# A change to a kernel

A Trainium2 kernel in raw Bass. Each change is traced through the code before it is run; then its result is given, and at the end why.

## The inputs

From the reference program:

~~~python
kernel_name = 'mk_gnn_preln_d4_gnn_r16_606a63'
~~~

The reference program's inputs, by name, type and shape:

~~~text
x: float32 [3125, 64]
src: int32 [100000]
dst: int32 [100000]
edge_type_8: int32 [100000]
edge_weight: float32 [100000]
edge_weight_n2: float32 [100000]
L0_gnn_W: float32 [64, 64]
L0_gnn_b: float32 [64]
L0_gnn_deg_coeff: float32 [2]
L0_gnn_coeff_param: float32 [3]
L0_gnn_scale_param: float32 [1]
L1_gnn_W_self: float32 [64, 64]
L1_gnn_b_self: float32 [64]
L1_gnn_W: float32 [8, 64, 64]
L1_gnn_att_src: float32 [8, 64]
L1_gnn_att_dst: float32 [8, 64]
L1_gnn_bias: float32 [8, 64]
L2_gnn_We1: float32 [128, 128]
L2_gnn_be1: float32 [128]
L2_gnn_We2: float32 [128, 1]
L2_gnn_be2: float32 [1]
L2_gnn_Wn1: float32 [192, 128]
L2_gnn_bn1: float32 [128]
L2_gnn_Wn2: float32 [128, 64]
L2_gnn_bn2: float32 [64]
L3_gnn_W_l: float32 [64, 256]
L3_gnn_b_l: float32 [256]
L3_gnn_W_r: float32 [64, 256]
L3_gnn_b_r: float32 [256]
L3_gnn_att: float32 [4, 64]
L3_gnn_bias_gat: float32 [64]
L3_gnn_gamma1: float32 [64]
L3_gnn_beta1: float32 [64]
L3_gnn_W1: float32 [64, 256]
L3_gnn_b1: float32 [256]
L3_gnn_W2: float32 [256, 64]
L3_gnn_b2: float32 [64]
L3_gnn_gamma2: float32 [64]
L3_gnn_beta2: float32 [64]
~~~

## The kernel

This version passes the check below. Parts that the changes do not touch are left out, as marked.

~~~python
from contextlib import ExitStack
import concourse.bass as bass
from concourse import mybir
ALU = mybir.AluOpType
ACT = mybir.ActivationFunctionType
AX = mybir.AxisListType
F32 = mybir.dt.float32
I32 = mybir.dt.int32
BF16 = mybir.dt.bfloat16
P = 128
N = 3125
NT = 25
NP = P * NT
NV = N // NT
E = 100000
K = 8
T = 784
EP = P * T
EL = E - (P - 1) * T
NG = T // K
LOOPS = NG // 2
D = 64
R = 8
H = 4
HD = H * D
HID = 128
FF = 256
NB = 5
NBATCH = NT // NB
# ... lines 30 to 34 left out
GW, NW = W // K, T // W
# ... lines 36 to 41 left out
FILL = [NT, NT + 1] + list(range(NT)) + list(range(NT + 2, NT + T // PB))
EARLY = 4
LATE = (22, 23)
ORDER = sorted(range(NT + T // PB), key=lambda t: (t + 1) / NT if t < NT else (t - NT + 1) / (T // PB))
UNITS = T // 4
W2 = HID + D
W3 = HD + H
# ... lines 49 to 56 stand in the diff
    def __init__(self, engine):
        self.engine, self.count = engine, {}
    def done(self, instruction, semaphore):
        self.count[semaphore.name] = self.count.get(semaphore.name, 0) + 1
        instruction.then_inc(semaphore, 1)
        self.engine.wait_ge(semaphore, self.count[semaphore.name])
class Beats:
    def __init__(self, engine, semaphore, each):
        self.engine, self.semaphore, self.each, self.g, self.k = engine, semaphore, each, 0, each
    def group(self, g):
        assert self.k == self.each, (self.semaphore.name, self.k)
        self.g, self.k = g, 0
    def add(self, instruction):
        instruction.then_inc(self.semaphore, 1)
        self.k += 1
    def wait(self, back=0):
        value = self.g * self.each + (self.k - back)
        if not isinstance(value, int) or value > 0:
            self.engine.wait_ge(self.semaphore, value)
    def done(self, instruction):
        self.add(instruction)
        self.wait()
# ... lines 79 to 84 left out
def quads(engine, body, apart=0):
    for g in range(6):
        body(g, g % 4, (g // 4, g // 2))
    with engine.Fori(0, (NG - 6 - apart) // 4) as i:
        for u in range(4):
            body(i * 4 + (6 + u), (6 + u) % 4, (i + (6 + u) // 4, i * 2 + (6 + u) // 2))
    for g in range(NG - apart, NG):
        body(g, g % 4, (g // 4, g // 2))
# ... lines 93 to 102 left out
def gnn_program(nc, x, src, dst, etype, adj_v, deg_v, w0, b0, deg_coeff, coeff_param, scale_param,
# ... lines 104 to 106 left out
    with ExitStack() as ctx:
        def sb(name, shape, dt=F32):
            return ctx.enter_context(nc.sbuf_tensor(name, shape, dt))
        def sem(name):
            return ctx.enter_context(nc.semaphore(name))
# ... lines 112 to 115 left out
        tab2, tab3 = dram("tab2", [NP, W2]), dram("tab3", [NP, W3])
        put1 = dram("put1", [EP + NP, 2 * R])
        put2, put3 = dram("put2", [EP + NP, HID]), dram("put3", [EP + NP, W3])
        rows1, rows2, rows3 = dram("rows1", [NP, 2 * R]), dram("rows2", [NP, HID]), dram("rows3", [NP, W3])
        spill1, spill3 = dram("spill1", [EP, D]), dram("spill3", [EP, HD])
# ... lines 121 to 123 left out
        meta = sb("meta", [P, NG, M_W], I32)
        ring = sb("ring", [P, GW, M_W], I32)
# ... lines 126 to 128 left out
        ns = sb("ns", [P, T])
# ... lines 130 to 133 left out
        score_sb = sb("score", [P, NP])
        hst_c = score_sb[:, 0:NB * D].rearrange("p (j c) -> p j c", c=D)
        hT_c = score_sb[:, NB * D:NB * D + BC].rearrange("p (j n) -> p j n", n=P)
        score = score_sb[:, 0:H * T].rearrange("p (h t) -> p h t", t=T)
# ... lines 138 to 145 left out
        xn, hn, agg = (sb(n, [P, NT, D]) for n in ("xn", "hn", "agg"))
# ... lines 147 to 174 left out
        arena = sb("arena", [P, AREA])
        psum = ctx.enter_context(nc.psum_tensor("psum", [P, 8, 512], F32))
        def area(at, *shape):
            n = 1
            for s in shape:
                n *= s
            assert at + n <= AREA
            v = arena[:, at:at + n]
            if len(shape) == 2:
                v = v.rearrange("p (a b) -> p a b", b=shape[1])
            if len(shape) == 3:
                v = v.rearrange("p (a b c) -> p a b c", b=shape[1], c=shape[2])
            return v
# ... lines 188 to 191 left out
        def bank(b, n=1):
            return psum[:, b:b + n, :].rearrange("p a b -> p (a b)")
        names = [("b0", D, b0), ("b_self", D, b_self), ("bias_rel", R * D, bias_rel), ("be1", HID, be1),
                 ("we2", HID, we2), ("bn2", D, bn2), ("b_l", HD, b_l), ("b_r", HD, b_r), ("att", HD, att),
# ... lines 196 to 213 left out
        words0 = arena[:, 26200:26200 + NG * 2 * K].bitcast(I32).rearrange("p (g w) -> p g w", w=2 * K)
        due_late = arena[0:1, 25200:25200 + GW * P].bitcast(I32).rearrange("o (u p) -> o u p", p=P)
        words0f = area(26200, NG, 2 * K)
# ... lines 217 to 232 left out
        hn_all = hn[:, :, :].rearrange("p i c -> p (i c)")
        piece_rows = hn_all[:, 0:PIECES * P].rearrange("p (w a c) -> p w a c", a=2, c=D)
        total0 = agg[:, :, :].rearrange("p i c -> p (i c)")
        g1, ds = quad(25200, D), area(12600, T, 2 * R)
        alpha1 = score[:, 0, :]
# ... lines 238 to 243 left out
        agg_all = agg[:, :, :].rearrange("p i c -> p (i c)")
# ... lines 245 to 254 left out
        red1 = area(4700, NB, D)
        tb2 = area(0, NB, W2)
        bn_rows = area(1000, NT, HID)
        g2, z2, hold2 = quad(0, W2), quad(6200, HID), area(10300, HID)
        pr2, e2, m2, st2 = area(10500, K, HID), area(11600, 4, K), pair(11700, D), pair(12800, 2 * D)
        agg2 = area(17100, NT, 2 * D)
        mst2, mT2, hidT2 = area(20300, NB, 2 * D), area(21000, BC), area(21700, BC)
# ... lines 262 to 268 stand in the diff
        hid3 = area(1700, 2, BC)
        red3 = area(3100, NB, D)
        bnv = area(3500, 6, D)
        x_in, blocks_in, edges_in, params_in = sem("x_in"), sem("blocks_in"), sem("edges_in"), sem("params_in")
        zero0_out, zero_out, zero3_out = sem("zero0_out"), sem("zero_out"), sem("zero3_out")
        cleared = [sem(f"cleared{s}") for s in range(4)]
        ends_in, fill_due_set = sem("ends_in"), sem("fill_due_set")
# ... lines 276 to 281 left out
        got = [sem(f"got{s}") for s in range(4)]
        kept = [sem(f"kept{s}") for s in range(4)]
# ... lines 284 to 290 left out
        rows_up = sem("rows_up")
        result_out = sem("result_out")
        padded, zeroed, consts = sem("padded"), sem("zeroed"), sem("consts")
        vec, turns = sem("vec"), sem("turns")
# ... lines 295 to 299 left out
        mixed_a, taken_a = sem("mixed_a"), sem("taken_a")
# ... lines 301 to 306 left out
        blocks_set, columns_up, spread0, alike_set, gained, taken0, apart = (
            sem(n) for n in ("blocks_set", "columns_up", "spread0", "alike_set", "gained", "taken0", "apart"))
        squared, norms_up, piece_up, piece_set, turned0, due_set = (
            sem(n) for n in ("squared", "norms_up", "piece_up", "piece_set", "turned0", "due_set"))
        similar, signs, bent, weighted, work0, summed0, sums_taken = (
            sem(n) for n in ("similar", "signs", "bent", "weighted", "work0", "summed0", "sums_taken"))
        made1, filled1, weights_set = sem("made1"), sem("filled1"), sem("weights_set")
# ... lines 314 to 320 stand in the diff
        soft_in, soft_exp = sem("soft_in"), sem("soft_exp")
        c_tail, c_turn, c_scan, c_back, c_in = (sem(n) for n in ("c_tail", "c_turn", "c_scan", "c_back", "c_in"))
        result_set = sem("result_set")
        ZEROS = 7 + 2 * NW
        def need(engine, semaphore, value):
            if not isinstance(value, int) or value > 0:
                engine.wait_ge(semaphore, value)
        def groups_at(s):
            return (NG - s + 3) // 4
        def after(n, s):
            return {1: 0, "2": 1, "3a": 2, 3: 3}[n] * groups_at(s) - (0 if n == 1 else 1)
        def last1(g):
            return isinstance(g, int) and g >= NG - 4
        def past(n, s):
            return {"1a": 0, "2": 1, "3a": 2}[n] * groups_at(s)
        def late(j, n):
            return not isinstance(j, int) or j >= n
        def before_of(g, s, uses, back=1):
            if isinstance(g, int):
                return (g - back) // 4, (g - back) // 2
            return uses[0] - (1 if s < back else 0), uses[1] - (back + 1 - s % 2) // 2
# ... lines 342 to 367 left out
        def group_rows(table, g, groups=1):
            return table[0:EP, :].rearrange(by_edge, t=T)[:, bass.ds(g * K, groups * K), :]
        def states_before(n, s):
            return groups_at(s) * (n if s % 2 == 0 else min(n, 2))
        def clear(engine, table, count, width, semaphore):
            engine.dma_start(table.rearrange("p (n w) -> p n w", w=width),
                             over(zero[:, 0:width].unsqueeze(1), P, count, width)).then_inc(semaphore, 16)
        def clear_columns(engine, table, at, columns, parts, semaphore):
            engine.dma_start(table[0:EP, :].rearrange(by_edge, t=T)[:, bass.ds(at, columns), :].rearrange("p t c -> p (t c)").rearrange("p (n w) -> p n w", n=parts),
                             over(zero[:, 0:columns * table.shape[1] // parts].unsqueeze(1), P, parts, columns * table.shape[1] // parts)).then_inc(semaphore, 16)
# ... lines 378 to 381 left out
        def last_block_load(engine, tile, array):
# ... lines 383 to 386 left out
            engine.dma_start(tile[rest:rest + 1, (PIECES - 1) * P:(PIECES - 1) * P + E % P], array[whole + rest * P:E].unsqueeze(0)).then_inc(blocks_in, 16)
        block = ctx.enter_context(nc.Block())
        @block.sync
        def _(sp):
# ... lines 391 to 395 left out
            with nc.allow_non_contiguous_dma(reason="the last edge of each early window"):
                sp.dma_start(ends_w[0:1, :], dst[W * P - 1:EARLY * W * P:W * P].unsqueeze(0)).then_inc(ends_in, 16)
            def edge_load(tile, array):
                for lo, hi in ((0, SPREAD), (SPREAD, P - 1)):
                    sp.dma_start(tile[lo:hi, 0:T], array[lo * T:hi * T].rearrange("(p t) -> p t", t=T)).then_inc(edges_in, 16)
                sp.dma_start(tile[P - 1:P, 0:EL], array[EP - T:E].unsqueeze(0)).then_inc(edges_in, 16)
            def edge_loads():
                sp.wait_ge(padded, 8)
                edge_load(ints[:, 1:T + 1], dst)
                with nc.allow_non_contiguous_dma(reason="one neighbour of each partition's edges"):
                    sp.dma_start(ints[1:P, 0:1], dst[T - 1::T].unsqueeze(1)).then_inc(edges_in, 16)
                    sp.dma_start(ints[0:P - 1, T + 1:T + 2], dst[T::T].unsqueeze(1)).then_inc(edges_in, 16)
# ... lines 408 to 422 left out
            def ring_load(n, g, s, *used):
                for semaphore, value in used:
                    need(sp, semaphore, value)
                sp.dma_start(ring[:, s, :], meta[:, bass.ds(g, 1), :].rearrange("p a w -> p (a w)")).then_inc(ring_in[s], 16)
            def clear_window(w):
                clear_columns(sp, put1, w * W, W, 1, zero_out)
                clear_columns(sp, put2, w * W, W, GW, zero_out)
# ... lines 430 to 462 left out
            def spill1a(g, s, use):
                sp.wait_ge(got[s], use * 16 * K + 16 * K)
                sp.dma_start(group_rows(spill1, g), g1[:, s, :, :]).then_inc(kept[s], 16)
            def load1a(g, s, uses):
                if late(g, 4):
                    ring_load("1a", g, s, (got[s], uses[0] * 16 * K))
                if late(g, 3) and not last1(g - 3):
                    spill1a(g - 3, (s - 3) % 4, before_of(g, s, uses, 3)[0])
            quads(sp, load1a, apart=4)
            def table2(b):
                sp.wait_ge(taken, 15 + b + 1)
                sp.wait_ge(rows_up, b + 1)
                sp.sem_inc(turns, 1)
                sp.dma_start(tab2.rearrange(by_node, i=NT)[:, bass.ds(b * NB, NB), :], tb2).then_inc(tab_out, 16)
                at = bass.ds(b * NB, NB)
                sp.dma_start(rows2.rearrange(by_node, i=NT)[:, at, :], bn_rows[:, at, :]).then_inc(rows_out, 16)
            for b in range(NBATCH):
# ... lines 480 to 496 stand in the diff
                sp.wait_ge(taken_a, 10 + 3 * b + 3)
                sp.wait_ge(rows_up, NBATCH + 2 * b + 2)
                sp.sem_inc(turns, 1)
                sp.dma_start(tab3.rearrange(by_node, i=NT)[:, bass.ds(b * NB, NB), :], tb3[:, bass.ds(b * NB, NB), :]).then_inc(tab_out, 16)
                at = bass.ds(b * NB, NB)
                sp.dma_start(rows3.rearrange(by_node, i=NT)[:, at, :], xr_rows[:, at, :]).then_inc(rows_out, 16)
            for b in range(NBATCH):
                table3(b)
# ... lines 505 to 511 stand in the diff
                    sp.wait_ge(made3b, g - 3)
                sp.dma_start(gc3[:, s, :, :], group_rows(spill3, g)).then_inc(loaded[s], 16)
            for s in range(4):
                sp.wait_ge(kept[s], 16 * (2 * groups_at(s) - 1))
            sp.wait_ge(scored, NG)
            quads(sp, load3c)
# ... lines 518 to 522 left out
        def _(pool):
# ... lines 524 to 526 left out
            tally.done(pool.affine_select(out=ident[:, :], in_=ident[:, :], compare_op=ALU.not_equal, fill=1.0, base=0,
                                          pattern=[[-1, P]], channel_multiplier=1), consts)
            tally.done(pool.affine_select(out=lower[:, :], in_=ones[:, :], compare_op=ALU.is_gt, fill=0.0, base=0,
                                          pattern=[[-1, P]], channel_multiplier=1), consts)
            tally.done(pool.affine_select(out=upper[:, :], in_=ones[:, :], compare_op=ALU.is_gt, fill=0.0, base=0,
                                          pattern=[[1, P]], channel_multiplier=-1), consts)
            tally.done(pool.affine_select(out=valid[:, :], in_=ones[:, :], compare_op=ALU.is_ge, fill=0.0, base=NV - 1,
# ... lines 534 to 547 left out
            def ready(*waits):
                for semaphore, value in waits:
                    need(pool, semaphore, value)
                pool.sem_inc(turns, 1)
            def put(n, table, rows, batch=None):
                for i in range(NT) if batch is None else range(batch * NB, batch * NB + NB):
                    pool.indirect_dma_start(out=table[:, :], out_offset=bass.IndirectOffsetOnAxis(ap=zidx[:, i:i + 1], axis=0),
                                            in_=rows[:, i, :], in_offset=None).then_inc(put_out, 16)
            def hold(n, table, rows, index=dst0[:, 0:1]):
                pool.indirect_dma_start(out=rows, out_offset=None, in_=table[:, :],
                                        in_offset=bass.IndirectOffsetOnAxis(ap=index, axis=0)).then_inc(hold_in, 16)
            def gather(n, table, rows, word, h):
                for k in range(K):
# ... lines 561 to 566 stand in the diff
                pool.indirect_dma_start(out=rows, out_offset=None, in_=table[:, :], in_offset=last).then_inc(open_moved, 16)
                ready((ended, use))
                pool.indirect_dma_start(out=table[:, :], out_offset=last, in_=rows, in_offset=None).then_inc(open_moved, 16)
                ready((open_moved, 32 * n))
            def collect_batches(table, index, rows, landed, batches=range(NBATCH)):
                for i in range(batches[0] * NB, batches[-1] * NB + NB):
                    pool.indirect_dma_start(out=rows[:, i, :], out_offset=None, in_=table[:, :],
                                            in_offset=bass.IndirectOffsetOnAxis(ap=index[:, i:i + 1], axis=0)).then_inc(landed[i // NB], 16)
            def collect(n, table, index, rows, before=None):
                for i in range(NT):
                    if before is not None and i and i % NB == 0:
                        ready((agg_in, 16 * (before + i)))
                    pool.indirect_dma_start(out=rows[:, i, :], out_offset=None, in_=table[:, :],
                                            in_offset=bass.IndirectOffsetOnAxis(ap=index[:, i:i + 1], axis=0)).then_inc(agg_in, 16)
            def add0(w):
                if w:
                    ready((apart, w * 2 + 2 * GW + 2))
                for u in range(GW):
                    if w == 0:
                        ready((apart, u * 2 + 3))
# ... lines 587 to 589 left out
                    for k in range(K):
                        pool.indirect_dma_start(out=weights0[:, :], out_offset=bass.IndirectOffsetOnAxis(ap=words0[:, g, k:k + 1], axis=0),
                                                in_=words0f[:, g, K + k:K + k + 1], in_offset=None).then_inc(added[u], 16)
# ... lines 593 to 610 left out
            def gather1(g, s, uses):
                ready((ring_in[s], uses[0] * 16 + 16), *(((kept[s], uses[0] * 16),) if late(g, 4) else ()))
                gather("1a", tab1, g1, M_REL, s)
            quads(pool, gather1)
# ... lines 615 to 618 left out
            collect_batches(state1, eidx, agg, arrived)
            for b in range(NBATCH):
                ready((rows_up, b + 1), (taken, 15 + b + 1))
                put(2, put2, bn_rows, b)
            ready((rows_out, 16 * (1 + NBATCH)), (tab_out, 16 * (1 + 2 * NBATCH)), (put_out, 16 * 2 * NT))
            hold(2, rows2, hold2)
            def gather2(g, s, uses):
                ready((ring_in[s], (uses[0] + past("2", s)) * 16 + 16),
                      *(((summed2, g - 3), (made2, g - 3)) if not isinstance(g, int) or g >= 4 else ()))
                gather("2", tab2, g2, M_SRC, s)
            quads(pool, gather2)
            whole_segments(2, state2, 2, open_sum[:, 0:2 * D])
            collect_batches(state2, eidx, agg2, arrived)
            for b in range(NBATCH):
                ready((taken_a, 10 + 3 * b + 3), (rows_up, NBATCH + 2 * b + 2), *(((zero3_out, 16 * NG),) if b == 0 else ()))
                put(3, put3, xr_rows, b)
            ready((rows_out, 16 * (1 + 2 * NBATCH)), (tab_out, 16 * (1 + 3 * NBATCH)), (put_out, 16 * 3 * NT))
# ... lines 636 to 644 stand in the diff
                for k in range(KD, K):
                    message = pool.tensor_tensor(y3[:, s % 2, k, :].rearrange("p (h c) -> p h c", c=D),
                                                 gc3[:, s, k, 0:HD].rearrange("p (h c) -> p h c", c=D),
                                                 over(score[:, :, bass.ds(g * K, K)][:, :, k:k + 1], P, H, D), ALU.mult)
                message.then_inc(made3b, 1)
            quads(pool, messages3)
            whole_segments(3, state3, 4, open_sum[:, 0:D])
            collect(3, state3, eidx, agg)
        PARAMS = 16 * (7 + 5 + len(row_loads) + 5)
        @block.scalar
        def _(act):
# ... lines 656 to 670 left out
            for table in (state1, state2, state3):
                act.dma_start(table[EP:EP + P, :], zero[:, 0:table.shape[1]]).then_inc(zero_out, 16)
                act.dma_start(table[EP + P:, :], zero[0:1, 0:table.shape[1]]).then_inc(zero_out, 16)
# ... lines 674 to 687 left out
            with nc.allow_non_contiguous_dma(reason="bias columns"):
                act.dma_start(colb[:, 0:1], bn1.unsqueeze(1)).then_inc(params_in, 16)
                act.dma_start(colb[:, 1:3], b_f1.rearrange("(a p) -> p a", a=2)).then_inc(params_in, 16)
                for half in range(2):
                    act.dma_start(colb[half * D:(half + 1) * D, 3:4], b0.unsqueeze(1)).then_inc(params_in, 16)
# ... lines 693 to 695 left out
            def deviation_of(use, b):
                act.wait_ge(root_in, use + 1)
                at = bass.ds(b * NB, NB)
                act.activation(lnv[:, 2, at], lnv[:, 1, at], ACT.Sqrt, bias=sc[:, 13:14], scale=1.0 / D).then_inc(root_out, 1)
            def lift(s, b, read=None):
                act.wait_ge(turned, 5 * s + b + 1)
                if read is None or isinstance(b, int) and b == 0:
# ... lines 703 to 730 left out
            def pick1(u, h):
# ... lines 732 to 734 left out
                if late(u, 2):
# ... lines 736 to 747 left out
            def load1c(g, s, uses):
                act.wait_ge(kept[s], uses[0] * 16 + 16)
# ... lines 750 to 752 left out
            def messages1(g, s, use, again):
                rows = g1 if last1(g) else gc1
                if last1(g):
                    act.wait_ge(got[s], 16 * K * groups_at(s))
                else:
                    act.wait_ge(loaded[s], use * 16 + 16)
                if again:
                    act.wait_ge(filled1, (g - 3) * K + 1)
                    act.wait_ge(states_out[s], use * 16)
# ... lines 762 to 782 left out
            def keep_states(use, work, run, table, rows, g, s, uses):
# ... lines 784 to 787 left out
                act.dma_start(group_rows(table, g, 2), rows[:, s:s + 2, :, :].rearrange("p a k d -> p (a k) d")).then_inc(states_out[s], 16)
            def pass_sums(use, work, run, reset, table, rows):
                def marks_and_states(g, s, uses):
# ... lines 791 to 795 left out
                    act.activation(reset[:, s:s + 2, :, 1:K], over(marks.unsqueeze(2), P, 2, D, K - 1), ACT.Copy).then_inc(resets, 1)
                    if late(g, 2):
                        keep_states(use, work, run, table, rows, g - 2, (s - 2) % 4, before_of(g, s, uses, 2))
                act.wait_ge(weights_set, use + 1)
# ... lines 800 to 802 left out
            def ends2(b):
# ... lines 804 to 807 left out
                act.activation(tb2[:, 2:4, 0:HID], halves[:, :, 0:HID], ACT.Copy).then_inc(rows_up, 1)
# ... lines 809 to 842 left out
            def rows3_of(b):
                for n, j in enumerate(ACT3):
# ... lines 845 to 847 left out
                    act.activation(xr_rows[:, i, 0:HD], sides[:, HD:2 * HD], ACT.Copy).then_inc(rows_up, 1)
# ... lines 849 to 861 left out
            def keep3a(g, s, uses):
                act.wait_ge(got[s], (uses[0] + past("3a", s)) * 16 * K + 16 * K)
                act.dma_start(group_rows(spill3, g), g3[:, s, :, 0:HD]).then_inc(kept[s], 16)
            quads(act, keep3a)
            for s in range(4):
                act.wait_ge(kept[s], 16 * (2 * groups_at(s) - 1))
            for r in range(H):
                act.wait_ge(soft_in, 3 + r + 1)
                act.activation(score[:, r, :], score[:, r, :], ACT.Exp).then_inc(soft_exp, 1)
# ... lines 871 to 883 left out
        def _(pe):
            pe.wait_ge(consts, 8)
            def turn_blocks(first, last, use):
                for n, rows in ((0, keyt), (1, baset)):
                    pe.wait_ge(blocks_set, use * 2 + n + 1)
# ... lines 889 to 892 left out
            pe.wait_ge(apart, 1)
# ... lines 894 to 915 left out
            pe.wait_ge(apart, 2 * GW + 2)
# ... lines 917 to 941 left out
            def spread(column, b, at):
                return pe.matmul(bank(b)[:, at:at + P], lhsT=over(column, P, P), rhs=ident[:, :], start=True, stop=True)
            def carry(use, tail, width):
                pe.wait_ge(c_tail, use + 1)
                pe.transpose(bank(0)[0:width, 0:P], tail, ident[:, :]).then_inc(c_turn, 1)
                pe.wait_ge(c_scan, use + 1)
# ... lines 948 to 981 left out
            spread(flags[:, 0:1], 2, 0).then_inc(spread_up, 1)
            spread(flags[:, 1:2], 2, P).then_inc(spread_up, 1)
# ... lines 984 to 1044 left out
            def sift1(u, h):
                pe.wait_ge(hot1, u + 1)
                if late(u, 2):
# ... lines 1048 to 1053 left out
            def source_scores(u, h):
                spread1_of(u, h)
                if late(u, 1):
# ... lines 1057 to 1063 left out
            carry(4, y1[:, (NG - 1) % 4, K - 1, :], D)
            pe.wait_ge(c_in, 5)
            products(2, lambda b: mix(2, b, wrel_all, wself_full[:, :]))
            def mix2(b):
                need(pe, rows_up, b)
                mix(3, b, we1_full[:, :, :].rearrange("d a f -> d (a f)"), cut=False)
            products(3, mix2)
            pe.wait_ge(rows_up, NBATCH)
            pe.wait_ge(taken, 4 * NBATCH)
            def add_up(n, rows_of, banks, per_bank, width, g, s, uses, filled, steps, used, each, reads, summed):
                pe.wait_ge(got[s], (uses[0] + past(n, s)) * 16 * K + 16 * K)
                pe.wait_ge(filled, g * steps + K)
                if not isinstance(g, int) or g >= 2:
                    pe.wait_ge(used, (g - 2) * each + reads)
                for j in range(banks):
                    columns = slice(j * per_bank, (j + 1) * per_bank)
                    place = bank(s % 2 * banks + j).rearrange("p (k c) -> p k c", c=width)
                    pe.matmul(place, lhsT=ident[:, :], rhs=rows_of[0][:, s, columns, 0:width], start=True, stop=False)
                    mm = pe.matmul(place, lhsT=ident[:, :], rhs=rows_of[1][:, s, columns, 0:width], start=False, stop=True)
                mm.then_inc(summed, 1)
            quads(pe, lambda g, s, uses: add_up("2", (g2, z2), 2, 4, HID, g, s, uses, filled2, K, work2, 2, 1, summed2))
# ... lines 1085 to 1114 left out
            def mix3(b):
                pe.wait_ge(lifted, place(5, b) + 1)
                for j in range(NB):
                    if j == 4:
                        pe.wait_ge(taken, 20 + min(b + 2, NBATCH))
                        for i in range(NB):
                            pe.matmul(bank(3)[:, NB * D + i * 2 * H:NB * D + (i + 1) * 2 * H], lhsT=hT_c[:, i, :],
                                      rhs=wla_full[:, :, :].rearrange("d a h -> d (a h)"), start=True, stop=True)
                    if j in (0, 4):
                        pe.wait_ge(rows_up, NBATCH + 2 * b + (j == 4))
# ... lines 1125 to 1131 left out
                if b < NBATCH - 1:
                    turn2(b + 1)
                if b:
                    mix3(b - 1)
                if b < NBATCH - 1:
                    mlp2(b + 1)
                turn_from(place(5, b), hst_c)
# ... lines 1139 to 1145 stand in the diff
            carry(9, heads[:, 0:H], H)
            def head_sum(g, s, uses):
                h = s % 2
                pe.wait_ge(made3, g * KD + KD)
                pe.wait_ge(made3b, g + 1)
                if not isinstance(g, int) or g >= 2:
                    pe.wait_ge(work3c, (g - 1) * 2)
                for head in range(H):
                    mm = pe.matmul(bank(h).rearrange("p (c k) -> p k c", k=K), lhsT=ident[:, :],
                                   rhs=y3[:, h, :, head * D:(head + 1) * D], start=(head == 0), stop=(head == H - 1))
                mm.then_inc(heads3, 1)
            quads(pe, head_sum)
            carry(10, run3[:, (NG - 1) % 4, :, K - 1], D)
# ... lines 1159 to 1185 left out
        def _(dve):
            tally = Tally(dve)
            def step(instruction):
                tally.done(instruction, vec)
            def spread(ap, *shape):
                return ap.to_broadcast(list(shape))
            dve.memset(zero[:, :], 0.0).then_inc(zeroed, 1)
            for tile, value in ((dst_b[:, (PIECES - 1) * P:], N - 1), (src_b[:, (PIECES - 1) * P:], N)):
                dve.memset(tile, value).then_inc(padded, 1)
            for tile in (adj_b, deg_b):
                dve.memset(tile[:, (PIECES - 1) * P:], 0.0).then_inc(padded, 1)
            for tile, value in ((ints[:, 0:T + 1], N), (ints[:, T + 1:T + 2], -1), (srci, N), (typei, 0)):
                dve.memset(tile, value).then_inc(padded, 1)
# ... lines 1199 to 1214 left out
            def keys_of(first, last):
# ... lines 1216 to 1224 left out
                step(dve.tensor_tensor(far, dst_at, spread(dstf[:, at, 0:1], PB, n, P), ALU.is_equal))
                step(dve.tensor_tensor(dst_at, rows_at, spread(piece_row[0:PB, at].unsqueeze(2), PB, n, P), ALU.subtract))
# ... lines 1227 to 1233 left out
            def columns(tile, n, use, *ranges):
                dve.wait_ge(columns_up, use * 2 + n + 1)
# ... lines 1236 to 1267 left out
            def take_gains(u, h):
                dve.wait_ge(gained, u + 1)
                dve.tensor_reduce(gain[:, bass.ds(u * 4, 4)], bank(2 + h)[:, 0:12].rearrange("p (k a) -> p k a", a=3), AX.X, ALU.add).then_inc(taken0, 1)
            def merge(first, batch, groups, units_done):
                dve.wait_ge(alike_set, units_done)
                dve.scalar_tensor_tensor(out=later[:, batch], in0=later[:, batch], scalar=1.0, in1=trash[:, batch], op0=ALU.min, op1=ALU.mult).then_inc(apart, 1)
                dve.wait_ge(taken0, units_done)
                dve.wait_ge(apart, first + 1)
                dve.tensor_tensor(words0f[:, groups, K:2 * K], by_group(base[:, batch]), by_group(gain[:, batch]), ALU.add)
                dve.tensor_tensor(words0[:, groups, 0:K], by_group(key[:, batch]), by_group(later[:, batch]), ALU.subtract).then_inc(apart, 1)
# ... lines 1278 to 1352 left out
            def norm_batch(use, b, squares_of=None):
# ... lines 1354 to 1362 left out
                dve.wait_ge(root_out, use + 1)
# ... lines 1364 to 1377 left out
            def nodes0(b):
# ... lines 1379 to 1381 left out
                dve.tensor_tensor(wh[:, bass.ds(b * NB, NB), :], bank(0)[:, 0:NB * D].rearrange("p (j c) -> p j c", c=D),
                                  spread(row["b0"].unsqueeze(1), P, NB, D), ALU.add).then_inc(taken, 1)
# ... lines 1384 to 1391 left out
            deg, cum, end, first_edge, has, at = (nodev[:, k, :] for k in range(6))
# ... lines 1393 to 1399 left out
            def one_hot(i, h, first):
# ... lines 1401 to 1403 left out
                for hots, place, width in ((hot_p, pn, P), (hot_i, im, NT)):
                    dve.tensor_tensor(hots[:, h * K:h * K + K, :], spread(ladder[:, 0:width].unsqueeze(1), P, K, width),
                                      spread(place[:, bass.ds(g * K, K)].unsqueeze(2), P, K, width), ALU.is_equal).then_inc(hot, 1)
# ... lines 1407 to 1409 left out
            dve.wait_ge(tallied, 1 + NG)
# ... lines 1411 to 1429 left out
            def mark(marks, g, k):
                return marks[:, bass.ds(g * K, K)][:, k:k + 1]
            def fill(beats, rows, first, g, s, k):
                if k == 0:
                    beats.group(g)
                beats.wait()
                before = rows[:, s, k - 1, :] if k else first if isinstance(g, int) and g == 0 else rows[:, (s - 1) % 4, K - 1, :]
                beats.add(dve.scalar_tensor_tensor(out=rows[:, s, k, :], in0=before, scalar=mark(ns, g, k), in1=rows[:, s, k, :],
                                                   op0=ALU.mult, op1=ALU.add))
            dve.wait_ge(turned0, 2)
            ends, group, rounds = cT[0:1, 0:P], cin[0:1, :], open_sum[0:1, :]
# ... lines 1441 to 1587 left out
            def over_partitions(use, source, width, op):
# ... lines 1589 to 1595 left out
                dve.wait_ge(c_turn, use + 1)
# ... lines 1597 to 1602 left out
                dve.wait_ge(c_back, use + 1)
# ... lines 1604 to 1659 left out
            def sum_in(beats, run, values, g, s):
                beats.group(g)
                beats.wait()
                before = zero[:, 0:D] if isinstance(g, int) and g == 0 else run[:, (s - 1) % 4, :, K - 1]
                beats.add(dve.scalar_tensor_tensor(out=values[:, :, 0], in0=before, scalar=mark(ns, g, 0), in1=values[:, :, 0],
                                                   op0=ALU.mult, op1=ALU.add))
            def sum_up(use, beats, run, reset, values, g, s, uses):
# ... lines 1667 to 1669 left out
                beats.wait()
# ... lines 1671 to 1679 left out
            dve.wait_ge(filled1, NG * K)
# ... lines 1681 to 1717 left out
            def nodes2(b):
# ... lines 1719 to 1721 left out
                beats2t.wait()
# ... lines 1723 to 1728 left out
                beats2t.wait()
# ... lines 1730 to 1740 left out
            def relu2(g, h):
                beats2.group(g)
                beats2.wait()
                dve.wait_ge(summed2, g + 1)
                beats2.add(dve.scalar_tensor_tensor(out=pr2, in0=bank(2 * h, 2).rearrange("p (k c) -> p k c", c=HID), scalar=0.0,
                                                    in1=spread(row["we2"].unsqueeze(1), P, K, HID), op0=ALU.max, op1=ALU.mult))
            def reduce2(g, h):
                beats2.wait()
                need(dve, gate2, g - 1 if not isinstance(g, int) else max(g - 1, 0))
                beats2.add(dve.tensor_reduce(e2[:, h, :], pr2, AX.X, ALU.add))
            def sum2(g, s, uses, k):
                h = s % 2
                if k == 0:
                    scans2.group(g)
                    dve.wait_ge(made2, g + 1)
                    if late(g, 2):
                        before = (s - 2) % 4
                        dve.wait_ge(states_out[before], (before_of(g, s, uses, 2)[0] + (1 + states_before(1, before))) * 16)
                start = isinstance(g, int) and g == 0 and k == 0
                prior = st2[:, h, k - 1, :] if k else st2[:, 1 - h, K - 1, :]
                scans2.wait(1 if k else 0)
                scans2.add(dve.scalar_tensor_tensor(out=st2[:, h, k, 0:D], in0=zero[:, 0:D] if start else prior[:, 0:D],
                                                    scalar=mark(ns, g, k), in1=m2[:, h, k, :],
                                                    op0=ALU.mult, op1=ALU.add))
                scans2.wait(1)
                scans2.add(dve.scalar_tensor_tensor(out=st2[:, h, k, D:2 * D], in0=lowest[:, :] if start else prior[:, D:2 * D],
                                                    scalar=mark(neg, g, k), in1=m2[:, h, k, :],
                                                    op0=ALU.add, op1=ALU.max))
            def edges2(g, s, uses):
                dve.wait_ge(loaded[s], uses[0] * 16 + 16 * (1 + after("2", s)))
                for k in range(K):
                    fill(fills2, z2, hold2, g, s, k)
                    if late(g, 2) and k == 1:
                        relu2(g - 2, s % 2)
                    if late(g, 2) and k == 3:
                        reduce2(g - 2, s % 2)
                    if late(g, 3):
                        sum2(g - 3, (s - 3) % 4, before_of(g, s, uses, 3), k)
            quads(dve, edges2)
            for g in range(NG - 3, NG):
                if g > NG - 3:
# ... lines 1782 to 1785 left out
            dve.wait_ge(scan2, NG * 2 * K)
# ... lines 1787 to 1800 left out
            step(dve.tensor_tensor(xn[:, :, :], xn[:, :, :], hn[:, :, :], ALU.add))
            beats2n = Beats(dve, node_vec[4], 1)
            def stage2(b):
# ... lines 1804 to 1808 left out
                dve.tensor_scalar(hst[:, :, :], hn[:, bass.ds(b * NB, NB), :], 1.0, None, ALU.mult).then_inc(staged, 1)
            def nodes2b(b):
                beats2n.group(b)
                dve.wait_ge(mixed, 20 + b + 1)
                red = area(22400, NB, D)
                beats2n.done(dve.tensor_tensor(red, bank(3)[:, 0:NB * D].rearrange("p (j c) -> p j c", c=D),
                                               spread(row["bn2"].unsqueeze(1), P, NB, D), ALU.add))
                dve.tensor_tensor(xn[:, bass.ds(b * NB, NB), :], xn[:, bass.ds(b * NB, NB), :], red, ALU.add).then_inc(taken, 1)
                dve.wait_ge(taken, 20 + b + 1)
            def nodes3(b):
                at = bass.ds(b * NB, NB)
                for j in DVE3:
                    dve.wait_ge(mixed_a, 10 + NB * b + j + 1)
                    if j == 4:
                        linear = bank(3)[:, NB * D:NB * D + NB * 2 * H].rearrange("p (j a) -> p j a", a=2 * H)
                        dve.tensor_copy(tb3[:, at, HD:W3], linear[:, :, 0:H])
                        dve.tensor_copy(xr_rows[:, at, HD:W3], linear[:, :, H:2 * H])
                    sides, i = bank(j % 3), b * NB + j
                    dve.tensor_copy(tb3[:, i, 0:HD], sides[:, 0:HD])
                    dve.tensor_copy(xr_rows[:, i, 0:HD], sides[:, HD:2 * HD]).then_inc(taken_a, 1)
            step(dve.tensor_scalar(rowb[:, 0:HD], row["att"], 1.0 - SLOPE, None, ALU.mult))
            att_relu = rowb[:, 0:HD]
            stage2(0)
            stage2(1)
            for b in range(NBATCH):
                nodes2b(b)
                norm_batch(11 + b, b)
                if b:
                    dve.wait_ge(turned, place(5, b - 1) + 1)
                dve.tensor_scalar(hst_c[:, :, :], hn[:, bass.ds(b * NB, NB), :], 1.0, None, ALU.mult).then_inc(staged, 1)
                if b:
                    nodes3(b - 1)
                if b + 2 < NBATCH:
# ... lines 1842 to 1889 stand in the diff
            segment_totals(6, score, f3, H, "max", neg[:, :], lambda: neg_last[:, :], spare3, lambda: penalty(late3))
            for r in range(H):
                step(dve.tensor_tensor(score[:, r, :], score[:, r, :], f3[:, r, :], ALU.subtract))
                dve.sem_inc(soft_in, 1)
            segment_totals(8, score, f3, H, "sum", ns[:, :], lambda: nl[:, :], spare3, lambda: first_last[:, :], ready=lambda r: dve.wait_ge(soft_exp, 3 + r + 1))
            step(dve.tensor_scalar(f3, f3, 1e-16, None, ALU.max))
            step(dve.reciprocal(f3, f3))
            step(dve.tensor_tensor(score, score, f3, ALU.mult))
# ... lines 1898 to 1903 left out
            def edges3c(g, s, uses):
                behind = late(g, 2)
                makes3.group(g)
# ... lines 1907 to 1909 left out
                for k in range(KD):
                    makes3.add(dve.tensor_tensor(y3[:, s % 2, k, :].rearrange("p (h c) -> p h c", c=D),
                                                 gc3[:, s, k, 0:HD].rearrange("p (h c) -> p h c", c=D),
                                                 spread(score[:, :, bass.ds(g * K, K)][:, :, k:k + 1], P, H, D), ALU.mult))
                    if behind and k == 0:
                        sum_in(sums3, run3, sums_of(s), g - 2, (s - 2) % 4)
                    if behind and k == 2:
                        sum_up(1, sums3, run3, reset3, sums_of(s), g - 2, (s - 2) % 4, before_of(g, s, uses, 2))
            quads(dve, edges3c)
            for g in (NG - 2, NG - 1):
# ... lines 1920 to 1922 left out
            dve.wait_ge(work3c, NG * 2)
# ... lines 1924 to 1927 left out
            step(dve.tensor_tensor(hn[:, :, :], hn[:, :, :], spread(row["bias_gat"].unsqueeze(1), P, NT, D), ALU.add))
            step(dve.tensor_tensor(xn[:, :, :], xn[:, :, :], spread(row["beta2"].unsqueeze(1), P, NT, D), ALU.add))
            dve.wait_ge(agg_in, 16 * NT)
            step(dve.scalar_tensor_tensor(out=agg[:, :, :], in0=agg[:, :, :], scalar=1.0 / H, in1=hn[:, :, :], op0=ALU.mult, op1=ALU.add))
            def batch_norm(n, gamma, beta):
                col = [bnv[:, k, :] for k in range(6)]
                def over_nodes(rows, use):
                    step(dve.tensor_reduce(col[0], rows.rearrange("p i c -> p c i"), AX.X, ALU.add))
                    dve.sem_inc(to_spread, 1)
                    dve.wait_ge(spread_up, 3 + use + 1)
                over_nodes(agg[:, :, :], 2 * n)
                step(dve.tensor_scalar(col[1], bank(0)[:, 0:D], 1.0 / N, None, ALU.mult))
                step(dve.tensor_tensor(agg[:, :, :], agg[:, :, :], spread(col[1].unsqueeze(1), P, NT, D), ALU.subtract))
                step(dve.tensor_tensor(cg, agg[:, :, :], agg[:, :, :], ALU.mult))
# ... lines 1942 to 1947 left out
                step(dve.tensor_tensor(agg[:, :, :], agg[:, :, :], spread(col[4].unsqueeze(1), P, NT, D), ALU.mult))
                if beta:
                    step(dve.tensor_tensor(agg[:, :, :], agg[:, :, :], spread(row[beta].unsqueeze(1), P, NT, D), ALU.add))
            batch_norm(0, "gamma1", "beta1")
            beats3n = Beats(dve, node_vec[6], 1)
            def nodes3b(b):
                beats3n.group(b)
                dve.wait_ge(mixed, 25 + b + 1)
                beats3n.done(dve.tensor_tensor(red3, bank(4)[:, 0:NB * D].rearrange("p (j c) -> p j c", c=D),
                                               spread(row["b_f2"].unsqueeze(1), P, NB, D), ALU.add))
                dve.tensor_tensor(agg[:, bass.ds(b * NB, NB), :], agg[:, bass.ds(b * NB, NB), :], red3, ALU.add).then_inc(taken, 1)
            node_phase(6, agg, nodes3b)
            dve.wait_ge(taken, 6 * NBATCH)
            batch_norm(1, "gamma2", None)
            tally.done(dve.tensor_tensor(xn[:, :, :], xn[:, :, :], agg[:, :, :], ALU.add), result_set)
# ... lines 1963 to 1981 left out
~~~

## The check

Each version is built for the chip and then run in the instruction-level simulator with its race detector on. The run must end, and the outputs must be finite and agree with the reference within bounds. A version can fail by a data race, a semaphore race, a deadlock, NaN or inf, wrong values, a read of memory that it has not written, or a refusal by the build. The simulator fills memory that was never written with NaN and refuses most reads of bytes that still belong to an earlier tile.

## Change 1, to the kernel above

~~~diff
--- before.py
+++ after.py
@@ -49,8 +49,7 @@
 SLOPE = 0.2
 M_SRC, M_REL, M_W = 0, K, 2 * K
 SPREAD = 112
-STEPS3 = 7
-READS3 = 3
+STEPS3 = 6
 KD = 5
 AREA = 27780
 class Tally:
@@ -262,7 +261,7 @@
         tb3 = area(8000, NT, W3)
         xr_rows = area(1400, NT, W3)
         g3, z3, hold3 = quad(0, W3), quad(8400, W3), area(16800, W3)
-        pr3, rs3, zl3 = area(17100, K, HD), area(19200, K, H), area(19300, K, H)
+        pr3, rs3 = area(17100, K, HD), area(19200, K, H)
         f3, spare3, late3 = area(19400, H, T), area(22600, T), area(23400, T)
         gc3, y3, st3 = quad(0, HD), pair(8400, HD), quad(12600, D)
         run3, reset3 = area(14700, 4, D, K), area(16800, 4, D, K)
@@ -314,7 +313,7 @@
         split1, spread1, hot1, sifting, picked1 = (sem(n) for n in ("split1", "spread1", "hot1", "sifting", "picked1"))
         apart1 = sem("apart1")
         filled2, summed2, work2, gate2, made2, scan2 = (sem(n) for n in ("filled2", "summed2", "work2", "gate2", "made2", "scan2"))
-        filled3, summed3, work3, scored = (sem(n) for n in ("filled3", "summed3", "work3", "scored"))
+        filled3, work3, scored = (sem(n) for n in ("filled3", "work3", "scored"))
         made3, made3b, heads3, work3c = sem("made3"), sem("made3b"), sem("heads3"), sem("work3c")
         resets, state_rows = sem("resets"), sem("state_rows")
         ended = sem("ended")
@@ -480,17 +479,15 @@
                 table2(b)
             sp.wait_ge(put_out, 16 * 2 * NT)
             sp.wait_ge(rows_out, 16 * (1 + NBATCH))
-            def load_group(n, put_rows, rows, filled_to, summed, g, s, uses):
+            def load_group(n, put_rows, rows, g, s, uses, *free):
                 again = not isinstance(g, int) or g >= 4
                 ring_load(n, g, s, *(((got[s], (uses[0] + past(n, s)) * 16 * K),) if again else ()))
                 if again:
-                    sp.wait_ge(filled_to, (g - 3) * K + 1)
-                    sp.wait_ge(summed, g - 3)
-                    if n == "3a":
-                        sp.wait_ge(work3, (g - 4) * STEPS3 + READS3)
+                    for semaphore, value in free:
+                        sp.wait_ge(semaphore, value)
                 sp.dma_start(rows[:, s, :, :], group_rows(put_rows, g)).then_inc(loaded[s], 16)
             def load2(g, s, uses):
-                load_group("2", put2, z2, filled2, summed2, g, s, uses)
+                load_group("2", put2, z2, g, s, uses, (filled2, (g - 3) * K + 1), (summed2, g - 3))
                 clear_columns(sp, put3, g * K, K, 2, zero3_out)
             quads(sp, load2)
             def table3(b):
@@ -505,7 +502,7 @@
             sp.wait_ge(put_out, 16 * 3 * NT)
             sp.wait_ge(rows_out, 16 * (1 + 2 * NBATCH))
             sp.wait_ge(tab_out, 16 * (1 + 3 * NBATCH))
-            quads(sp, lambda g, s, uses: load_group("3a", put3, z3, filled3, summed3, g, s, uses))
+            quads(sp, lambda g, s, uses: load_group("3a", put3, z3, g, s, uses, (filled3, (g - 3) * K)))
             def load3c(g, s, uses):
                 if not isinstance(g, int) or g >= 4:
                     sp.wait_ge(made3, (g - 3) * KD)
@@ -561,6 +558,11 @@
                     pool.indirect_dma_start(out=rows[:, h, k, :], out_offset=None, in_=table[:, :],
                                             in_offset=bass.IndirectOffsetOnAxis(ap=ring[:, h, word + k:word + k + 1], axis=0)
                                             ).then_inc(got[h], 16)
+            def gather_add(n, table, rows, word, h):
+                for k in range(K):
+                    pool.indirect_dma_start(out=rows[:, h, k, :], out_offset=None, in_=table[:, :],
+                                            in_offset=bass.IndirectOffsetOnAxis(ap=ring[:, h, word + k:word + k + 1], axis=0),
+                                            compute_op=ALU.add).then_inc(got[h], 16)
             def whole_segments(n, table, use, rows):
                 last = bass.IndirectOffsetOnAxis(ap=open_end[:, :], axis=0)
                 ready(*((states_out[s], 16 * states_before(n, s)) for s in range(4)))
@@ -636,9 +638,9 @@
             hold(3, rows3, hold3)
             def gather3(g, s, uses):
                 ready((ring_in[s], (uses[0] + past("3a", s)) * 16 + 16),
-                      *(((summed3, g - 3), (work3, (g - 4) * STEPS3 + READS3), (kept[s], (uses[0] + groups_at(s) - 1) * 16)) if not isinstance(g, int) or g >= 4 else ()))
-                gather("3a", tab3, g3, M_SRC, s)
-            quads(pool, gather3)
+                      (filled3, g * K + K + (0 if isinstance(g, int) and g == NG - 1 else 1)))
+                gather_add("3a", tab3, g3, M_SRC, s)
+            quads(pool, gather3, apart=4)
             pool.wait_ge(weights_set, 2)
             def messages3(g, s, uses):
                 ready((loaded[s], uses[0] * 16 + 16 * (1 + after(3, s))), *(((heads3, g - 1),) if late(g, 2) else ()))
@@ -1139,7 +1141,6 @@
             mix3(NBATCH - 1)
             pe.wait_ge(taken_a, 10 + 3 * NBATCH)
             pe.wait_ge(rows_up, 3 * NBATCH)
-            quads(pe, lambda g, s, uses: add_up("3a", (g3, z3), 4, 2, HD, g, s, uses, filled3, K, work3, STEPS3, READS3, summed3))
             carry(6, tails[:, 0:H], H)
             carry(7, heads[:, 0:H], H)
             carry(8, tails[:, 0:H], H)
@@ -1842,48 +1843,59 @@
                     stage2(b + 2)
             nodes3(NBATCH - 1)
             dve.wait_ge(taken_a, 10 + 3 * NBATCH)
+            dve.wait_ge(rows_up, 3 * NBATCH)
+            step(dve.tensor_reduce(agg[:, :, :], xr_rows[:, :, 0:HD].rearrange("p i (h c) -> p i c h", c=D), AX.X, ALU.add))
+            step(dve.tensor_tensor(agg[:, :, :], agg[:, :, :], spread(has.unsqueeze(2), P, NT, D), ALU.mult))
+            step(dve.scalar_tensor_tensor(out=hn[:, :, :], in0=agg[:, :, :], scalar=-1.0 / H, in1=hn[:, :, :], op0=ALU.mult, op1=ALU.add))
+            att_up = bank(4)[:, 0:HD]
+            step(dve.tensor_copy(att_up, att_relu))
             dve.wait_ge(hold_in, 16 * (PIECES + 3))
             fills3, beats3 = Beats(dve, filled3, K), Beats(dve, work3, STEPS3)
             halves3 = [slice(0, K // 2), slice(K // 2, K)]
-            def relu3(g, h, part):
+            def fill3(g, s, uses, k):
+                if k == 0:
+                    fills3.group(g)
+                    if late(g, 4):
+                        dve.wait_ge(scored, g - 3)
+                        dve.wait_ge(kept[s], (uses[0] + groups_at(s) - 1) * 16)
+                fills3.wait()
+                before = g3[:, s, k - 1, :] if k else hold3 if isinstance(g, int) and g == 0 else g3[:, (s - 1) % 4, K - 1, :]
+                fills3.add(dve.scalar_tensor_tensor(out=g3[:, s, k, :], in0=before, scalar=mark(ns, g, k), in1=z3[:, s, k, :],
+                                                    op0=ALU.mult, op1=ALU.add))
+            def relu3(g, s, use, part):
                 if part == 0:
                     beats3.group(g)
-                    dve.wait_ge(summed3, g + 1)
+                    dve.wait_ge(got[s], (use + past("3a", s)) * 16 * K + 16 * K)
                     need(dve, scored, g)
                 columns = halves3[part]
-                beats3.add(dve.scalar_tensor_tensor(out=pr3[:, columns, :], in0=bank(4 * h + 2 * part, 2).rearrange("p (k c) -> p k c", c=HD),
-                                                    scalar=0.0, in1=spread(att_relu.unsqueeze(1), P, K // 2, HD), op0=ALU.max, op1=ALU.mult))
+                beats3.add(dve.scalar_tensor_tensor(out=pr3[:, columns, :], in0=g3[:, s, columns, 0:HD],
+                                                    scalar=0.0, in1=spread(att_up.unsqueeze(1), P, K // 2, HD), op0=ALU.max, op1=ALU.mult))
             def reduce3(part):
                 columns = slice(part * K // 4, (part + 1) * K // 4)
                 beats3.wait(part)
                 beats3.add(dve.tensor_reduce(rs3[:, columns, :], pr3[:, columns, :].rearrange("p k (h c) -> p k h c", c=D), AX.X, ALU.add))
-            def linear3(g, s):
-                beats3.add(dve.tensor_tensor(zl3, g3[:, s, :, HD:W3], z3[:, s, :, HD:W3], ALU.add))
-            def score3(g):
+            def score3(g, s):
                 dve.wait_ge(work3, g * STEPS3 + STEPS3)
-                dve.tensor_tensor(score[:, :, bass.ds(g * K, K)].rearrange("p h k -> p k h"), rs3, zl3, ALU.add).then_inc(scored, 1)
+                dve.tensor_tensor(score[:, :, bass.ds(g * K, K)].rearrange("p h k -> p k h"), rs3, g3[:, s, :, HD:W3], ALU.add).then_inc(scored, 1)
             def edges3(g, s, uses):
                 dve.wait_ge(loaded[s], uses[0] * 16 + 16 * (1 + after("3a", s)))
                 for k in range(K):
-                    fill(fills3, z3, hold3, g, s, k)
+                    fill3(g, s, uses, k)
                     if late(g, 3) and k == 0:
-                        score3(g - 3)
+                        score3(g - 3, (s - 3) % 4)
                     if late(g, 2):
                         if k in (1, 3):
-                            relu3(g - 2, s % 2, k // 2)
-                        if k == 2:
-                            linear3(g - 2, (s - 2) % 4)
+                            relu3(g - 2, (s - 2) % 4, before_of(g, s, uses, 2)[0], k // 2)
                         if k >= 4:
                             reduce3(k - 4)
             quads(dve, edges3)
-            score3(NG - 3)
+            score3(NG - 3, (NG - 3) % 4)
             for g in (NG - 2, NG - 1):
-                relu3(g, g % 2, 0)
-                linear3(g, g % 4)
-                relu3(g, g % 2, 1)
+                relu3(g, g % 4, g // 4, 0)
+                relu3(g, g % 4, g // 4, 1)
                 for part in range(4):
                     reduce3(part)
-                score3(g)
+                score3(g, g % 4)
             dve.wait_ge(scored, NG)
             for s in range(4):
                 dve.wait_ge(kept[s], 16 * (2 * groups_at(s) - 1))
~~~

### Trace

1. Hunks in order.
- `STEPS3` goes 7 to 6, and `READS3` goes.
- `zl3` is removed from the arena.
- Semaphore `summed3` is removed.
- `load_group` takes a list of waits. Pass "2" keeps `filled2`, `summed2`. Pass "3a" waits `(filled3, (g - 3) * K)`.
- `gather_add` is new: an indirect DMA with `compute_op=ALU.add`.
- `gather3` waits on `ring_in` and `filled3`, adds into `g3`, and runs with `apart=4`.
- The PE pass `add_up("3a", ...)` is removed.
- DVE gains a correction of `hn` through `agg`, a PSUM copy `att_up` in bank 4, `fill3` (z3 to g3), and `relu3`/`score3` reading `g3`.

2. Algebra. `g3` used to hold xl[src] and `z3` the spread xr[dst]. Now `fill3` puts xr in `g3` and the DMA adds xl. ACT spills `g3[:, s, :, 0:HD]`, so `spill3` holds xl + xr. Is the message then wrong? Softmax weights of one segment sum to 1, so each head's total becomes sum(alpha·xl) + xr for a node with edges. The final line is agg·(1/H) + `hn`. The new lines reduce `xr_rows` over h, multiply by `has`, and add it times -1/H to `hn`. The terms cancel. The padded node N gets the same treatment if its `has` is 1. The lines that compute `has` are left out; its name and place after `first_edge` fit a 0/1 flag, but whether `nodev` is still intact cannot be read here.

3. Operands of the correction. `xr_rows[:, i, 0:HD]` comes from ACT with `rows_up`, two per batch: last value 5 + 10 = 15 = `3 * NBATCH`, now waited. DVE's share ends at `taken_a` 10 + 15, waited one line earlier. The reduce view is p,25,64,4 over X, giving [P,NT,D], the shape of `agg`. `step` waits after each instruction, covering the same-engine read-after-write that the Trainium skill's Vector engine page warns about. `agg` is next filled by `collect(3, ...)`, after Pool's messages, which depend on these DVE steps. `hn` already holds the normalised rows, and only additions to it are printed afterwards.

4. Overlaps. `xr_rows` is 1400..7900, `g3` is 0..8320, `tb3` is 8000..14500, `z3` is 8400..16720. `fill3(0)` now writes `g3` from DVE: can it overwrite rows still being put? It waits `loaded[0]`, whose DMA SP issues only after `put_out` 16·3·NT, `rows_out` and `tab_out`. Every reader of `xr_rows` and `tb3` has finished. `z3` loads may run beside the DVE reduce, but 7900 < 8400. `hold3` at 16800..17060 is ready by `hold_in`. `pr3` 17100..19148 and `rs3` 19200..19232 are disjoint from these.

5. Fill against the accumulating gather. Does fill read a row after xl has been added? Gather g waits `filled3 >= 8g+9`. For g=0 that is 9: group 0 filled and group 1's k=0 complete, the only later fill that reads `g3[:, 0, 7]`. Middle g=50: 409, fill (51,0). g=96: 777, fill (97,0). g=97 is a Python integer thanks to `apart=4` and waits 784, the total. The split: 6 + 22·4 = 94, then 94..97, so 98 groups are covered once. Each k has its own destination row, so no two adds share bytes. The DMA page places accumulation on SWDGE, which is Pool, with no cast.

6. Slot reuse of `g3`. `fill3(4)` waits `scored >= 1` and `kept[0] >= (1 + 25 - 1)*16`. Pass 1a kept 24 uses in slot 0 (the `last1` groups are skipped), so 25 means group 0 of 3a has been spilled. Slots 2 and 3 have 24 groups and 23 earlier spills: same arithmetic. `scored` g-3 means group g-4's score has read its last column. The spill waited on `got`, so the adds are done too. Later k of the group follow in DVE order.

7. `z3` and ring reuse. `fill3` is now the sole reader of `z3`, and no following group reads its last row. Load g waits `(g-3)*8`, i.e. groups 0..g-4 filled: g=4 gives 8. The ring reload waits `got[s]` at (uses+past)·128, group g-4's gather complete. Closed.

8. Deadlock. In `edges3(g)`, `relu3(g-2)` at k=1 waits for gather g-2, which needs `filled3` 8(g-1)+1: the first fill of group g-1, issued an iteration before. `score3(g-3)` runs at k=0. `fill3(g)` at k=0 needs score g-4, issued in iteration g-1 at k=0. Its `kept` needs gather g-4, long enabled. SP's ring load g needs gather g-4, needing fill (g-3,0), whose load precedes it on SP. Tail: `relu3(96)` and `relu3(97)` need 777 and 784, both reached inside `quads`. No cycle.

9. `beats3` counts. Per group there are two relus and four reduces: 6 = `STEPS3`. `reduce3(part)`: k=2+part, back=part, so it waits 6g+2, both relus. `score3` waits 6g+6. `relu3` needs `scored >= g`, so reduces of g-1 have finished before `pr3` is overwritten, and `score3(g-1)` has read `rs3`. `got` index: at g=4, s=0, slot is 2 and use (4-2)//4=0; at symbolic s=1 it is uses[0]-1 with slot 3. Correct.

10. PSUM. `att_up` is fp32, 256 columns of bank 4, written by DVE. `relu3` has one PSUM tensor and one SBUF tensor, so the PSUM page's limit of one PSUM tensor input is kept. Is PE still in bank 4? The waits on `taken_a` and `rows_up` follow the last `mixed_a`, after all earlier PE products. Printed `carry` transposes use bank 0, start after `c_tail`, and bank 4's next printed reader is `nodes3b`, much later. The ACT banks before `rows_up` are partly unseen, but precede its last increment.

11. Removed PE block. DVE's waits on its `summed3` increments ordered `score` writes against `hT_c` and `hst_c`. `nodes3(4)` waits the final `mixed_a`, which comes after those PE reads. `load3c` waits `scored` NG and all `kept`, at 2·groups-1, still the total. `summed3` and `zl3` have no remaining printed use.

12. Weighing. No printed line gives a fault. The riskiest new access is the DMA add into `g3[:, h, k, :]` beside the running fill, closed by `(filled3, g * K + K + ... 1)`. The reuse side is closed by the `scored` and `kept` waits in `fill3`. The remaining doubt is the unseen state of `has` and the unseen bank 4 users. The forecast is a pass.

Verdict before the run: it passes the check (chance of passing: 83 in 100).

### Result

The version passed the check. It also gave the right result on a Trainium2 chip.

## Why change 1 passed

A near version failed with a data race:

~~~text
RaceCondition: Single-core race (core 0)
READ(arena) without proper synchronization with prior op WRITE(arena) which is Activation instruction #2628, but this READ is only synchronized with Activation instructions through #2626.
Prior Instruction I-7210 : ACT Activation out=[dt.float32@arena_set+7380:[[27780, 128], [1, 256]]] in=[dt.float32@psum_set+256:[[4096, 128], [1, 256]], 0, 1, 0] func=ActivationFunctionType.Copy  update:S[rows_up]++1
Current Instruction I-16807 : DVE TensorReduce wait:S[taken_a]>=25 out=[dt.float32@agg_set:[[1600, 128], [1, 1600]]] in=[dt.float32@arena_set+1400:[[27780, 128], [260, 25], [1, 64], [64, 4]]] op=AluOpType.add axis=AxisListType.X  update:S[vec]++1
~~~

From that version to this one:

~~~diff
--- before.py
+++ after.py
@@ -641,5 +641,5 @@
                       (filled3, g * K + K + (0 if isinstance(g, int) and g == NG - 1 else 1)))
                 gather_add("3a", tab3, g3, M_SRC, s)
-            quads(pool, gather3)
+            quads(pool, gather3, apart=4)
             pool.wait_ge(weights_set, 2)
             def messages3(g, s, uses):
@@ -1844,4 +1844,5 @@
             nodes3(NBATCH - 1)
             dve.wait_ge(taken_a, 10 + 3 * NBATCH)
+            dve.wait_ge(rows_up, 3 * NBATCH)
             step(dve.tensor_reduce(agg[:, :, :], xr_rows[:, :, 0:HD].rearrange("p i (h c) -> p i c h", c=D), AX.X, ALU.add))
             step(dve.tensor_tensor(agg[:, :, :], agg[:, :, :], spread(has.unsqueeze(2), P, NT, D), ALU.mult))
~~~

The easiest break is the new reduction over `xr_rows[:, :, 0:HD]`. Those rows have two writers: DVE in `nodes3` and ACT in `rows3_of`. `taken_a` 10 + 15 = 25 counts only DVE's share. PE's last printed wait in the `j in (0, 4)` branch is `NBATCH + 2 * b + (j == 4)` = 14 at b = 4. So DVE, through `mixed_a`, learns of ACT up to 14 but not of increment 15.

The near version's message shows this. I-7210, a Copy with `S[rows_up]++1`, writes arena+7380 = 1400 + 23·260, row 23. I-16807 reads from 1400 with only `S[taken_a]>=25`, synchronised through ACT #2626, not #2628. The added `dve.wait_ge(rows_up, 3 * NBATCH)` asks for 15 and closes it. The message states the rule: a read must be synchronised with the earlier write.

`apart=4` closes another fault. Without it the first six groups and the loop's 23 rounds of four make 6 + 23·4 = 98, so g = 97 is symbolic, the exception `g == NG - 1` is missed, and the wait asks 785 of `filled3`, which ends at 784. From the code that would hang (not run to that end: the race was reported). With `apart=4`, 94 to 97 are Python integers and the last wait is 784.

The trace in hindsight. The forecast was right. Step 3 decided it, with `rows_up` 5 + 10 = 15 "now waited"; step 5 closed the tail count, 777 for g = 96 and 784 for g = 97. Step 10 is false in "bank 4's next printed reader is `nodes3b`": `relu3` reads `att_up`, which is `bank(4)[:, 0:HD]`, in every group before that. Steps 2 and 10 rested partly on left-out lines, the contents of `has` and unseen users of bank 4. The simulator pass and the right result on the chip settle both for this test. Step 12 ranked the accumulating DMA as riskiest, while the near run broke at the reduction that step 3 had closed.

To carry over. When a change adds a read of a buffer that two engines fill, check that the reader learns, by its own wait or through another engine's, of each writer's last increment for the rows it reads. When a wait has an exception for the last group, check that the loop hands that group over as a Python integer.
